# A change to a kernel

A Trainium2 kernel in raw Bass. Each change is traced through the code before it is run; then its result is given, and at the end why.

## The inputs

From the reference program:

~~~python
kernel_name = 'mk_xattn_ffn_d2_seqx_r4_020f58'
~~~

The reference program's inputs, by name, type and shape:

~~~text
x: float32 [4, 512, 512]
ctx_512: float32 [4, 512, 128]
L0_xattn_W_k: float32 [128, 128]
L0_xattn_b_k: float32 [128]
L0_xattn_ln_gamma: float32 [512]
L0_xattn_ln_beta: float32 [512]
L0_ffn_rn_pre1: float32 [512]
L0_ffn_rn_pre2: float32 [512]
L0_ffn_rn_post1: float32 [512]
L0_ffn_rn_post2: float32 [512]
L0_ffn_rn_post: float32 [512]
L0_ffn_w_gate: float32 [512, 2048]
L0_ffn_w_up: float32 [512, 2048]
L0_ffn_w_down: float32 [2048, 512]
L0_ffn_router_w: float32 [512, 8]
L0_ffn_router_scale: float32 [512]
L0_ffn_per_expert_scale: float32 [8]
L0_ffn_we_gate: float32 [8, 512, 256]
L0_ffn_we_up: float32 [8, 512, 256]
L0_ffn_we_down: float32 [8, 256, 512]
L1_xattn_q_norm_w: float32 [512]
L1_xattn_k_norm_w: float32 [128]
L1_xattn_w_out: float32 [512, 512]
L1_ffn_w_gate: float32 [2048, 512]
L1_ffn_w_up: float32 [2048, 512]
L1_ffn_w_down: float32 [512, 2048]
~~~

## The kernel

This version passes the check below. Parts that the changes do not touch are left out, as marked.

~~~python
from contextlib import ExitStack
import concourse.bass as bass
from concourse import mybir
ALU = mybir.AluOpType
ACT = mybir.ActivationFunctionType
AX = mybir.AxisListType
F32 = mybir.dt.float32
F32R = mybir.dt.float32r
BF16 = mybir.dt.bfloat16
P = 128
CREDIT = 2
LEAD = 4
def two_layers(nc, x_in, ctx_in, ctxT_in, wkT_in, bk_in, gamma_in, beta_in, ffn_w_in, rn_pre_in, rn_post_in,
              router_in, router_scale_in, expert_scale_in, q_w_in, k_w_in, woT_in, cos_in, sin_in, out):
    B, S, D = x_in.shape
    C = ctx_in.shape[2]
    NT = B * S // P
    TB = S // P
    KD = D // P
    NH = 16
    NG = 4
    HG = NH // NG
    HD = D // NH
    E = router_in.shape[1]
    HT = ffn_w_in.shape[0] // 3
    STEPS = HT * B
    SIM_SCALE = float(D) ** -0.5
    HEAD_SCALE = float(HD) ** -0.5
    ST = 3 * HD
    ctx = ExitStack()
    with ctx:
        def sem(name):
            return ctx.enter_context(nc.semaphore(name))
        def sb(name, shape, dt=F32, scope=None):
            return (scope or ctx).enter_context(nc.sbuf_tensor(name, shape, dt))
        ps = ctx.enter_context(nc.psum_tensor("ps", [P, 8, 512], F32))
        x = sb("x", [P, NT, D])
        ident = sb("ident", [P, P])
# ... lines 39 to 60 left out
        pv, psd, py, pz, rr = (sb("p_" + n, [P, 2, NT]) for n in ("v", "sd", "y", "z", "r"))
# ... lines 62 to 79 left out
        KT = sb("KT", [ST, B * NG, S], F32R)
# ... lines 81 to 131 left out
        QT = sb("QT", [ST, TB, HG, NG, P], F32R, b_scope)
        V = sb("V", [P, NT, C], F32, b_scope)
# ... lines 134 to 141 left out
        qa = sb("qa", [P, 2, D], F32, k_scope)
        qb = sb("qb", [P, 2, D], F32, k_scope)
        th = sb("th", [P, 2, D], F32R, k_scope)
        tl = sb("tl", [P, 2, D], F32R, k_scope)
        k_scope.close()
        Pr = sb("Pr", [P, 2, HG, S], F32, b_scope)
        PT = sb("PT", [P, 4, HG * P], F32, b_scope)
# ... lines 149 to 158 left out
        x_dram = nc.dram_tensor("x_dram", (P, NT, D), F32, kind="Internal").ap()
        ka_dram = nc.dram_tensor("ka_dram", (P, NT, C), F32, kind="Internal").ap()
        w_dram = nc.dram_tensor("w_dram", (2, P, TB, D), F32, kind="Internal").ap()
        q_dram = nc.dram_tensor("q_dram", (2, NT, P, D), F32R, kind="Internal").ap()
        k_dram = nc.dram_tensor("k_dram", (2, B, P, S), F32R, kind="Internal").ap()
        aff_dram = nc.dram_tensor("aff_dram", (E, NT * P), F32, kind="Internal").ap()
        def sems(*names):
            return [sem(n) for n in names]
# ... lines 167 to 188 left out
        squares_ready, g_parts, g_sum, g_added = sems("squares_ready", "g_parts", "g_sum", "g_added")
# ... lines 190 to 196 left out
        u_ready, qa_ready, qb_ready, qs_ready, q_turned, q_high, q_low = sems(
            "u_ready", "qa_ready", "qb_ready", "qs_ready", "q_turned", "q_high", "q_low")
        k_stored, kt_loaded, rows_scaled = sems("k_stored", "kt_loaded", "rows_scaled")
        q_high_stored = sems("q_high_stored0", "q_high_stored1")
        q_low_stored = sems("q_low_stored0", "q_low_stored1")
# ... lines 202 to 208 left out
        ENGINES = 5
        LN_EPS, RMS0_EPS, RMS1_EPS = 1e-5, 1e-6, 1e-5
        NU, LAG = TB * NG, 3
        def unit(n):
            return n % NU // NG, n % NG, n // NU
# ... lines 214 to 234 left out
        WAITING = [(LAG - 2, 0), (LAG - 1, 0)]
        FIRST = units_order(range(LAG), [], False)
        BODY = units_order(range(LAG, NU + LAG), WAITING, False)
        LAST = units_order(range(LAG, NU), WAITING, True)
        KEYS = [(n, kt) for n in range(NU + LAG) for kt in range(unit(n)[0] + 1)]
        PER_SEQ = TB * (TB + 1) // 2 * NG
        ACT_KEYS = [k for k in KEYS if k[1] % 2 == 0]
        DVE_KEYS = [k for k in KEYS if k[1] % 2 == 1]
        ACT_PER_SEQ, DVE_PER_SEQ = (sum(k[0] < NU for k in keys) for keys in (ACT_KEYS, DVE_KEYS))
        def bank_of(steps, i):
            before = 0 if steps is FIRST else LAG
            return 4 + (before + sum(s_[0] in ("turn", "project") for s_ in steps[:i])) % 2
        def count(b, per_seq, k):
            return b * per_seq + (k + LEAD)
        def end_of_unit(n, kt):
            return kt == unit(n)[0]
        NORMS = [(0, 0), (0, 1), (0, 2), (1, 0), (0, 3), (1, 1), (1, 2), (1, 3)]
        def row_no(k, b, i):
            return NORMS.index((k, b)) * TB + i
        def G_KINDS(b):
            return slice(0 if b + 1 < B else 1, 2 if b >= 0 else 1)
        def KINDS(b):
            return slice(0 if b + 1 < B else min(b - B + 2, 2), min(b + 2, 3))
        def end_phase(eng, n):
            eng.drain().then_inc(phase_done, 1)
            eng.wait_ge(phase_done, ENGINES * n)
        def step_no(part, i, j):
            return i * (2 * B) + (part * STEPS + j)
        def next_tile(part, i, j, chain_end):
            k = j // B + 1
            if j % B == 0:
                return None
            if isinstance(i, int) and 2 * i + k >= HT:
                if chain_end:
                    return None
                return part + 1, i * 2 + (part * HT + k), k % 2
            return part, i * 2 + (part * HT + k), k % 2
        @block.sync
        def _(sp):
# ... lines 274 to 296 left out
            def stream(part, i):
                for q in range(2):
                    sp.wait_ge(w_low, i * 6 + 3 * (part * HT + q + 1))
                    load(raw[:, q, :, :], ffn_w_in[bass.ds(i * 2 + (part * HT + q + 2), 1)].rearrange("o p m n -> p (o m) n")).then_inc(w_loaded[q], 16)
# ... lines 301 to 323 left out
            def residual_rows(t):
                if t < NT:
                    sp.wait_ge(g_added, t - TB + 1)
                    load(xr[:, t % TB, :], x_dram[:, t, :]).then_inc(xr_loaded[t % TB], 16)
            for b in range(B):
                sp.wait_ge(k_high, b + 1)
                load(k_dram[0, b].bitcast(F32), th[:, b % 2, :].bitcast(F32)).then_inc(k_stored, 16)
                sp.wait_ge(k_low, b + 1)
                load(k_dram[1, b].bitcast(F32), tl[:, b % 2, :].bitcast(F32)).then_inc(k_stored, 16)
                sp.wait_ge(k_stored, 32 * (b + 1))
                sp.sem_inc(k_spun, 1)
            for t in range(TB, 2 * TB):
                residual_rows(t)
            for t in range(NT):
                residual_rows(t + 2 * TB)
                sp.wait_ge(q_high, t + 1)
                load(q_dram[0, t].bitcast(F32), th[:, t % 2, :].bitcast(F32)).then_inc(q_high_stored[t % 2], 16)
                sp.wait_ge(q_low, t + 1)
                load(q_dram[1, t].bitcast(F32), tl[:, t % 2, :].bitcast(F32)).then_inc(q_low_stored[t % 2], 16)
            for q in range(2):
                sp.wait_ge(q_high_stored[q], 16 * (NT // 2))
# ... lines 345 to 357 left out
        def _(pool):
            chained = [0]
            def link(ins):
                chained[0] += 1
                ins.then_inc(pool_chain, 1)
                pool.wait_ge(pool_chain, chained[0])
# ... lines 364 to 377 left out
            nc.gpsimd.iota(desc[:, :], pattern=[[-1, E]], base=E, channel_multiplier=0,
                           allow_small_or_imprecise_dtypes=True).then_inc(consts_ready, 1)
            nc.gpsimd.memset(accD[:, :, :], 0.0).then_inc(acc_zero, 1)
            pool.wait_ge(x_spilled, 16)
# ... lines 382 to 384 left out
            def heads(a):
                return a.rearrange("p (h c) -> p h c", c=HD)
            def halves_swapped(out_, in_, table):
                mul(out=heads(out_)[:, :, 0:H2], in0=heads(in_)[:, :, H2:HD], in1=heads(table)[:, :, 0:H2], op=ALU.mult)
                return mul(out=heads(out_)[:, :, H2:HD], in0=heads(in_)[:, :, 0:H2], in1=heads(table)[:, :, H2:HD], op=ALU.mult)
            def times_table(out_, w_, table, t):
                n = out_.shape[-1] // HD
                return mul(out=heads(out_), in0=heads(w_), in1=table[:, t:t + 1, :].broadcast_to((P, n, HD)), op=ALU.mult)
# ... lines 393 to 430 left out
            def sum_parts(t):
                pool.wait_ge(g_parts, t + 1)
                mul(out=accD[:, t, :], in0=ta[:, t % TB, :], in1=tb[:, t % TB, :], op=ALU.add).then_inc(g_sum, 1)
            def query_sine(t):
                pool.wait_ge(u_ready, t + 1)
                if t >= 2:
                    pool.wait_ge(q_turned, t - 1)
                halves_swapped(qb[:, t % 2, :], u[:, t % TB, :], wsin[:, t % TB, :]).then_inc(qb_ready, 1)
            def load_queries(t, q_tile):
                for r, part in enumerate((0, 1, 0)):
                    fetch(QT[r * HD:(r + 1) * HD, t, :, :, :].rearrange("c h g n -> c h (g n)"),
                          q_tile(part).rearrange("(h c) m -> c h m", c=HD)).then_inc(qt_loaded[t], 16)
            def first_queries(t):
                pool.wait_ge(q_high_stored[t % 2], 16 * (t // 2 + 1))
                pool.wait_ge(q_low_stored[t % 2], 16 * (t // 2 + 1))
                load_queries(t, lambda part: q_dram[part, t])
# ... lines 447 to 449 left out
            for b in range(-1, B):
                for i in range(TB):
# ... lines 452 to 455 left out
                    if b == B - 1 and i == 0:
                        pool.wait_ge(g_added, NT)
                        pool.wait_ge(k_spun, B)
                        for r, part in enumerate((0, 0, 1)):
# ... lines 460 to 470 left out
        def _(pe):
            mm, turn = nc.tensor.matmul, nc.tensor.transpose
            def three(out_ap, ah, al, bh, bl, start, stop):
                mm(out_ap, ah, bh, start=start, stop=False)
                mm(out_ap, ah, bl, start=False, stop=False)
                return mm(out_ap, al, bh, start=False, stop=stop)
            def prep(k):
                for t in range(NT):
                    pe.wait_ge(xn_ready, NT * k + t + 1)
                    if t >= 2:
                        pe.wait_ge(xt_low, NT * k + t - 1)
                    for d in range(KD):
                        last = turn(ps[:, t % 2, d * P:(d + 1) * P], xn[:, t % 2, d * P:(d + 1) * P], ident[:, :])
                    last.then_inc(xt_turned, 1)
            def gate_up(part, i, j):
                s = step_no(part, i, j)
                w, q, b = j // B % 2, j % 2, j % B
                bs = slice(b * S, (b + 1) * S)
                if j % B == 0:
                    pe.wait_ge(w_low, i * 6 + (3 * (part * HT + j // B) + 2))
                pe.wait_ge(hid_low, s + (CREDIT - 1))
                for m, done in ((0, gate_done), (1, up_done)):
                    for d in range(KD):
                        dsl = slice(d * P, (d + 1) * P)
                        last = three(ps[:, 2 * m + q, :], wh[:, w, m, dsl], wl[:, w, m, dsl], xTh[:, d, bs], xTl[:, d, bs], d == 0, d == KD - 1)
                    last.then_inc(done, 1)
            def down(part, i, j):
                s = step_no(part, i, j)
                w, q = j // B % 2, j % 2
                if j % B == 0:
                    pe.wait_ge(w_low, i * 6 + (3 * (part * HT + j // B) + 3))
                pe.wait_ge(hid_low, s + (CREDIT + 1))
                pe.wait_ge(acc_added, s + CREDIT)
                for t in range(TB):
                    tsl = slice(t * P, (t + 1) * P)
                    last = three(ps[:, 4 + t, :], hidh[:, q, tsl], hidl[:, q, tsl], wh[:, w, 2, :], wl[:, w, 2, :], True, True)
                last.then_inc(out_done, 1)
            def ffn(part, chain_start, chain_end):
                if chain_start and part:
                    gate_up(part, 0, 0)
                with pe.Fori(0, HT // 2 - 1) as i:
                    for j in range(2 * B):
                        gate_up(part, i, j + 1)
                        down(part, i, j)
                for j in range(2 * B):
                    if j < 2 * B - 1 or not chain_end:
                        gate_up(part, HT // 2 - 1, j + 1)
                    down(part, HT // 2 - 1, j)
# ... lines 519 to 522 left out
            def project_context(b):
                pe.wait_ge(ctx_low, b + 1)
                three(ps[:, 2, :], wkh[:, :], wkl[:, :], cTh[:, :], cTl[:, :], True, True).then_inc(kv_done, 1)
                pe.wait_ge(kv_biased, b + 1)
                if b:
                    pe.wait_ge(kv_low, b)
                for j in range(TB):
                    last = turn(ps[:, 3, j * P:(j + 1) * P], kvf[:, j * P:(j + 1) * P], ident[:, :])
                last.then_inc(kv_turned, 1)
            def turn_rows(k, b):
                for i in range(TB):
                    m = row_no(k, b, i)
                    pe.wait_ge(xn_ready, m + 1)
                    if m >= 2:
                        pe.wait_ge(xt_low, m - 1)
                    for d in range(KD):
                        last = turn(ps[:, m % 2, d * P:(d + 1) * P], xn[:, m % 2, d * P:(d + 1) * P], ident[:, :])
                    last.then_inc(xt_turned, 1)
            def similarities(b):
# ... lines 542 to 548 left out
                for i in range(TB):
                    if b:
                        pe.wait_ge(a_scaled, TB * (b - 1) + i + 1)
                    isl = slice(i * P, (i + 1) * P)
                    three(ps[:, 4 + i, :], oTh[:, isl], oTl[:, isl], kvTh[:, b, :], kvTl[:, b, :], True, True).then_inc(sim_done, 1)
            project_context(0)
            turn_rows(0, 0)
# ... lines 556 to 565 left out
            def logits(b):
                bs = slice(b * S, (b + 1) * S)
                pe.wait_ge(xt_low, row_no(1, b, TB - 1) + 1)
                for d in range(KD):
                    last = three(ps[0:E, 4 + b, :], rwh[:, d, :], rwl[:, d, :], xTh[:, d, bs], xTl[:, d, bs], d == 0, d == KD - 1)
                last.then_inc(lg_done, 1)
# ... lines 572 to 575 left out
            for t in range(NT):
                last = turn(ps[:, 3, t * E:(t + 1) * E], lgT[:, t // TB, t % TB * P:(t % TB + 1) * P], ident[0:E, 0:E])
            last.then_inc(lg_turned, 1)
            gate_up(0, 0, 0)
            pe.wait_ge(aff_ready, 1)
            for t in range(NT):
                last = turn(ps[0:E, 4 + t // TB, t % TB * P:(t % TB + 1) * P], lg[:, t, :], ident[:, :])
            last.then_inc(aff_turned, 1)
            pe.wait_ge(aff_copied, 1)
            ffn(0, True, False)
            ffn(1, False, True)
            end_phase(pe, 2)
            pe.wait_ge(v_loaded, 32)
            for b in range(B):
                if b >= 2:
                    pe.wait_ge(k_low, b - 1)
                for t in range(TB):
                    last = turn(ps[:, b % 2, t * P:(t + 1) * P], ka[:, b * TB + t, :], ident[:, :])
                last.then_inc(k_turned, 1)
            pe.wait_ge(k_low, B)
            for t in range(NT):
                pe.wait_ge(qa_ready, t + 1)
                pe.wait_ge(qb_ready, t + 1)
                if t >= 2:
                    pe.wait_ge(q_low, t - 1)
                for d in range(KD):
                    dsl = slice(d * P, (d + 1) * P)
                    mm(ps[:, t % 2, dsl], qa[:, t % 2, dsl], ident[:, :], start=True, stop=False)
                    last = mm(ps[:, t % 2, dsl], qb[:, t % 2, dsl], ident[:, :], start=False, stop=True)
                last.then_inc(q_turned, 1)
            end_phase(pe, 3)
            def scores(b, n, hp):
                qt, g, db = unit(n)
                L = max(256, (qt + 1) * P)
                pe.wait_ge(exp_done, b * (2 * NU) + (2 * (n - 1) + hp + 1 + LEAD))
                if g == 0 and hp == 0:
                    pe.wait_ge(qt_loaded[qt], b * 48 + 48 * (db + 1))
                for h in (2 * hp, 2 * hp + 1):
                    mm(ps[:, h, 0:L], QT[:, qt, h, g, :],
                       KT[:, bass.ds(b * NG + (db * NG + g), 1), 0:L].rearrange("p o n -> p (o n)"), start=True, stop=True)
                    last = mm(ps[:, h, qt * P:(qt + 1) * P], identb[:, :], maskb[:, :], start=False, stop=True, skip_group_check=True)
                last.then_inc(s_done, 1)
            def bank_free(b, steps, i):
                users = [s_ for s_ in steps[:i] if s_[0] in ("turn", "project")]
                if len(users) >= 2:
                    kind, n, kt = users[-2]
                    if kind == "project":
                        pe.wait_ge(proj_added, count(b, TB, n + 1))
                    else:
                        wait_copied(b, n, kt)
                elif steps is not FIRST:
                    wait_copied(b, LAG - 1, 0)
                    pe.wait_ge(proj_added, count(b, TB, 0))
            def wait_copied(b, n, kt):
                if kt % 2:
                    pe.wait_ge(p_copied_dve, count(b, DVE_PER_SEQ, DVE_KEYS.index((n, kt)) + 1))
                else:
                    pe.wait_ge(p_copied_act, count(b, ACT_PER_SEQ, ACT_KEYS.index((n, kt)) + 1))
            def turn_p(b, n, kt, bank):
                if kt == 0:
                    pe.wait_ge(exp_done, count(b, 2 * NU, 2 * n + 2))
                for h in range(HG):
                    last = turn(ps[:, bank, h * P:(h + 1) * P], Pr[:, n % 2, h, kt * P:(kt + 1) * P], ident[:, :])
                last.then_inc(p_turned, 1)
            def values(b, n, kt):
# ... lines 641 to 646 left out
                for h in range(HG):
                    last = mm(ps[h * HD:(h + 1) * HD, 6 + n % 2, 0:P], Vb[:, kt, g * HD:(g + 1) * HD],
                              PT[:, KEYS.index((n, kt)) % 4, h * P:(h + 1) * P], start=(kt == 0), stop=end_of_unit(n, kt))
                last.then_inc(pv_done, 1)
                if end_of_unit(n, kt):
                    pe.wait_ge(rinv_ready, count(b, NU, n + 1))
                    turn(ps[:, 6 + n % 2, P:2 * P], rE[:, n % 4, :, :].rearrange("p h c -> p (h c)"), ident[:, :]).then_inc(o_done, 1)
            def project(b, qt, bank):
                pe.wait_ge(attn_low, count(b, TB, qt + 1))
                for g in range(NG):
                    last = three(ps[:, bank, :], aTh[:, qt % 2, g, :], aTl[:, qt % 2, g, :], woh[:, g, :], wol[:, g, :], g == 0, g == NG - 1)
                last.then_inc(proj_done, 1)
            def attend(b, steps):
                for i, (kind, n, k) in enumerate(steps):
                    if kind == "scores":
                        scores(b, n, k)
                    elif kind == "values":
                        values(b, n, k)
                    elif kind == "turn":
                        bank_free(b, steps, i)
                        turn_p(b, n, k, bank_of(steps, i))
                    elif kind == "project":
                        bank_free(b, steps, i)
                        project(b, n, bank_of(steps, i))
# ... lines 671 to 679 left out
            pe.wait_ge(xt_low, 3 * NT)
            ffn(2, True, True)
        @block.scalar
        def _(act):
            func = nc.scalar.activation
            chained, roots = [0], [0]
            def link(ins):
                chained[0] += 1
                ins.then_inc(act_chain, 1)
                act.wait_ge(act_chain, chained[0])
            def root():
                roots[0] += 1
                act.wait_ge(root_asked, roots[0])
                func(sd[:, :], vv[:, :], ACT.Sqrt).then_inc(root_done, 1)
            def prep(k):
                root()
                for t in range(NT):
                    act.wait_ge(xt_turned, NT * k + t + 1)
                    func(xTh[:, :, t * P:(t + 1) * P], ps[:, t % 2, :].rearrange("p (k n) -> p k n", k=KD), ACT.Copy).then_inc(xt_high, 1)
            def split_high(part, T, w, m):
                if m == 0:
                    act.wait_ge(out_done, T * B + (CREDIT - B))
                if part < 2 and m < 2:
                    for d in range(KD):
                        dsl = slice(d * P, (d + 1) * P)
                        last = func(wh[:, w, m, dsl], raw[:, w, m, dsl], ACT.Copy, scale=rnp[:, part, d:d + 1])
                else:
                    last = func(wh[:, w, m, :], raw[:, w, m, :], ACT.Copy)
                last.then_inc(w_high, 1)
            def step(part, i, j, chain_end):
# ... lines 710 to 720 left out
                act.wait_ge(out_done, s + (CREDIT - 1))
                func(hidh[:, q, :], hid[:, q, :], ACT.Copy).then_inc(hid_high, 1)
            def ffn(part, chain_start, chain_end):
                if chain_start and part:
# ... lines 725 to 740 left out
            def squares(k, a, t):
                link(func(xn[:, k, :], a[:, t, :], ACT.Square, accum_out=ssq[:, k, t:t + 1]))
            def expert_squares(b):
                act.wait_ge(acc_added, 2 * STEPS - B + b + 1 + CREDIT)
                for t in range(b * TB, (b + 1) * TB):
                    squares(1, accM, t)
            def first_split(m):
                if m < 2:
                    for d in range(KD):
                        dsl = slice(d * P, (d + 1) * P)
                        last = func(wh[:, 0, m, dsl], raw[:, 0, m, dsl], ACT.Copy, scale=rnp[:, 0, d:d + 1])
                else:
                    last = func(wh[:, 0, m, :], raw[:, 0, m, :], ACT.Copy)
                last.then_inc(w_high, 1)
            def a_root(kinds):
                roots[0] += 1
                act.wait_ge(root_asked, roots[0])
                func(a_sd[:, kinds, :], a_vv[:, kinds, :], ACT.Sqrt).then_inc(root_done, 1)
                act.wait_ge(rows_ready, roots[0])
            def g_root(b):
                kinds = G_KINDS(b)
                roots[0] += 1
                act.wait_ge(root_asked, roots[0])
                func(a_sd[:, kinds, :], a_vv[:, kinds, :], ACT.Sqrt).then_inc(root_done, 1)
                g_turns[0] += 1
                act.wait_ge(g_scaled, g_turns[0])
            g_turns = [0]
            def project_context(b):
                act.wait_ge(ctxT_loaded, 16 * (b + 1))
                if b:
                    act.wait_ge(kv_done, b)
                func(cTh[:, :], cT32[:, :], ACT.Copy).then_inc(ctx_high, 1)
                act.wait_ge(kv_done, b + 1)
                if b:
# ... lines 775 to 777 left out
                act.wait_ge(kv_biased, b + 1)
                func(kvTh[:, b, :], kvf[:, :], ACT.Copy).then_inc(kvT_high, 1)
                act.wait_ge(kv_turned, b + 1)
                func(kvh[:, TB * b:TB * (b + 1), :], ps[:, 3, :].rearrange("p (j c) -> p j c", c=C), ACT.Copy).then_inc(kv_high, 1)
            def normed_row(k, b, i):
                m, t = row_no(k, b, i), TB * b + i
                if m >= 2:
                    act.wait_ge(xt_turned, m - 1)
                func(xn[:, m % 2, :], x[:, t, :], ACT.Identity, bias=a_nmr[:, 2 * k, i:i + 1], scale=a_rs[:, 2 * k, i:i + 1]).then_inc(xn_ready, 1)
            def row_high(k, b, i):
                m, t = row_no(k, b, i), TB * b + i
                act.wait_ge(xt_turned, m + 1)
                if k:
                    act.wait_ge(pkv_done, b + 1)
                func(xTh[:, :, t * P:(t + 1) * P], ps[:, m % 2, :].rearrange("p (k n) -> p k n", k=KD), ACT.Copy).then_inc(xt_high, 1)
            def products_high(b):
                act.wait_ge(pkv_done, b + 1)
                if b:
                    act.wait_ge(sim_done, TB * b)
                func(oTh[:, :], ps[:, 2, :], ACT.Copy).then_inc(pkv_high, 1)
            def scaled(t):
                i = t % TB
                act.wait_ge(sim_done, t + 1)
                if t >= TB:
                    act.wait_ge(a_weighed, t - TB + 1)
                func(va[:, i, :], ps[:, 4 + i, :], ACT.Identity, bias=a_nmr[:, 1, i:i + 1], scale=a_rs[:, 1, i:i + 1]).then_inc(a_scaled, 1)
            def exponential(t):
                act.wait_ge(a_max, t + 1)
                if t >= TB:
                    act.wait_ge(a_added, t - TB + 1)
                func(vc[:, t % TB, :], vb[:, t % TB, :], ACT.Exp, bias=nma[:, t:t + 1], accum_out=sma[:, t:t + 1]).then_inc(a_exp, 1)
            def norm_rows(k, b, before=None):
                for i in range(TB):
                    if before:
                        before(i)
                    normed_row(k, b, i)
                    if i:
                        row_high(k, b, i - 1)
                row_high(k, b, TB - 1)
            act.wait_ge(wk_loaded, 32)
            func(wkh[:, :], wk32[:, :], ACT.Copy).then_inc(wk_high, 1)
            project_context(0)
            a_root(KINDS(-1))
# ... lines 821 to 842 left out
            act.wait_ge(rw_scaled, 1)
            func(rwh[:, :, :], rws[:, :, :], ACT.Copy).then_inc(rw_high, 1)
            end_phase(act, 1)
            a_root(KINDS(B))
# ... lines 847 to 851 left out
            for b in range(B):
                act.wait_ge(lg_done, b + 1)
                func(lgT[:, b, :], ps[0:E, 4 + b, :], ACT.Copy).then_inc(lg_copied, 1)
            act.wait_ge(aff_asked, 1)
            func(key[:, :, :], lg2[:, :, :], ACT.Exp).then_inc(aff_exp, 1)
            act.wait_ge(aff_turned, 1)
            func(lgT, ps[0:E, 4:8, :], ACT.Copy).then_inc(aff_copied, 1)
            ffn(0, True, False)
            ffn(1, False, True)
            end_phase(act, 2)
            roots[0] += 1
            act.wait_ge(root_asked, roots[0])
            func(psd[:, :, :], pv[:, :, :], ACT.Sqrt).then_inc(root_done, 1)
            def sum_squares(t):
                act.wait_ge(g_sum, t + 1)
                if t:
                    act.wait_ge(sum_squared, t)
                func(sq[:, :], accD[:, t, :], ACT.Square, accum_out=ssq[:, 2, t:t + 1]).then_inc(sum_squared, 1)
            def query_row(t):
                if t >= TB:
                    act.wait_ge(qa_ready, t - TB + 1)
                    act.wait_ge(qb_ready, t - TB + 1)
                func(u[:, t % TB, :], x[:, t, :], ACT.Identity, bias=a_nmr[:, 1, t % TB:t % TB + 1],
                     scale=a_rs[:, 1, t % TB:t % TB + 1]).then_inc(u_ready, 1)
            def query_high(t):
                act.wait_ge(q_turned, t + 1)
                if t >= 2:
                    act.wait_ge(q_high_stored[t % 2], 16 * (t // 2))
                func(th[:, t % 2, :], ps[:, t % 2, :], ACT.Copy).then_inc(q_high, 1)
            for i in range(TB):
                sum_squares(i)
            def keys_high(b):
                if b == 0:
                    act.wait_ge(wo_loaded, 16)
                    func(woh[:, :, :], wo32[:, :, :], ACT.Copy).then_inc(wo_high, 1)
                if b < B:
                    act.wait_ge(k_turned, b + 1)
                    if b >= 2:
                        act.wait_ge(k_spun, b - 1)
                    func(th[:, b % 2, :], ps[:, b % 2, :], ACT.Copy).then_inc(k_high, 1)
            for b in range(-1, B):
                if b == 0:
                    act.wait_ge(wo_low, 1)
                    act.wait_ge(k_spun, B)
                g_root(b)
                for i in range(TB + 1):
                    if b >= 0 and i < TB:
                        query_row(b * TB + i)
                    if b >= 0 and i:
                        query_high(b * TB + i - 1)
                    if b + 2 < B and i:
                        sum_squares((b + 2) * TB + i - 1)
                    if b == -1:
                        keys_high(i)
            for s_ in (exp_done, attn_high, p_copied_act, rt_copied):
                act.sem_inc(s_, LEAD)
            end_phase(act, 3)
            def exponential(b, n, hp):
                act.wait_ge(min_ready, count(b, 2 * NU, 2 * n + hp + 1))
                if hp == 0:
                    act.wait_ge(p_turned, count(b, PER_SEQ, KEYS.index((n - 1, 0)) if n else 0))
                    act.wait_ge(rinv_ready, count(b, NU, n - 3))
                for h in (2 * hp, 2 * hp + 1):
                    last = func(Pr[:, n % 2, h, 0:(unit(n)[0] + 1) * P], ps[:, h, 0:(unit(n)[0] + 1) * P], ACT.Exp,
                                bias=mnb[:, n % 2, h:h + 1], scale=-1.0, accum_out=smb[:, n % 4, h:h + 1])
                last.then_inc(exp_done, 1)
            def copy_p(b, n, kt, bank):
                act.wait_ge(p_turned, count(b, PER_SEQ, KEYS.index((n, kt)) + 1))
                act.wait_ge(pv_done, count(b, PER_SEQ, KEYS.index((n, kt)) - 3))
                func(PT[:, KEYS.index((n, kt)) % 4, :], ps[:, bank, :], ACT.Copy).then_inc(p_copied_act, 1)
            def copy_inverses(b, n):
                act.wait_ge(o_done, count(b, NU, n + 1))
                act.wait_ge(attn_ready, count(b, NU, n - 1))
                func(rT[:, n % 2, :], ps[:, 6 + n % 2, P:2 * P], ACT.Copy).then_inc(rt_copied, 1)
            def attend(b, steps):
                due, finished = [], []
                for i, (kind, n, k) in enumerate(steps):
# ... lines 929 to 943 left out
                    elif kind == "split":
# ... lines 945 to 947 left out
                        act.wait_ge(proj_done, count(b, TB, n - 1))
                        func(aTh[:, n % 2, :, :], aT[:, n % 2, :, :], ACT.Copy).then_inc(attn_high, 1)
            exponential(0, 0, 0)
            exponential(0, 0, 1)
# ... lines 952 to 956 left out
            prep(2)
            ffn(2, True, True)
        @block.vector
        def _(dve):
            V_ = nc.vector
            chained, roots = [0], [0]
            def link(ins):
                chained[0] += 1
                ins.then_inc(dve_chain, 1)
                dve.wait_ge(dve_chain, chained[0])
            def newton(dst, v, root, y, z):
                roots[0] += 1
                dve.sem_inc(root_asked, 1)
                dve.wait_ge(root_done, roots[0])
                link(V_.reciprocal(y, root))
                link(V_.tensor_tensor(out=z, in0=y, in1=y, op=ALU.mult))
                link(V_.tensor_tensor(out=z, in0=z, in1=v, op=ALU.mult))
                link(V_.tensor_scalar(z, z, -0.5, 1.5, ALU.mult, ALU.add))
                link(V_.tensor_tensor(out=dst, in0=y, in1=z, op=ALU.mult))
            def rsqrt(dst):
                newton(dst, vv[:, :], sd[:, :], r0[:, :], r1[:, :])
# ... lines 978 to 991 left out
            def deviations(mul, add, factor=None):
                for t in range(NT):
                    last = V_.bn_aggr(mv[:, t, :], bst[:, t, :])
                link(last)
                link(V_.tensor_scalar(vv[:, :], mv[:, :, 1], mul, add, ALU.mult, ALU.add))
                rsqrt(rs[:, :])
                if factor is not None:
                    link(V_.tensor_scalar(rs[:, :], rs[:, :], factor, None, ALU.mult))
                link(V_.scalar_tensor_tensor(out=nmr[:, :], in0=mv[:, :, 0], scalar=-1.0, in1=rs[:, :], op0=ALU.mult, op1=ALU.mult))
            def x_stats(arrivals=None):
                for t in range(NT):
                    if arrivals and t % TB == 0:
                        dve.wait_ge(arrivals[t // TB], 16)
                    last = V_.bn_stats(bst[:, t, :], x[:, t, :])
                link(last)
            def prep(k):
                def low(t):
                    dve.wait_ge(xt_high, NT * k + t + 1)
                    V_.tensor_tensor(out=xTl[:, :, t * P:(t + 1) * P], in0=ps[:, t % 2, :].rearrange("p (k n) -> p k n", k=KD),
                                     in1=xTh[:, :, t * P:(t + 1) * P].bitcast(F32), op=ALU.subtract).then_inc(xt_low, 1)
                for t in range(NT):
                    if t >= 2:
                        dve.wait_ge(xt_turned, NT * k + t - 1)
                    V_.tensor_scalar(xn[:, t % 2, :], x[:, t, :], mv[:, t, 0:1], rs[:, t:t + 1], ALU.subtract, ALU.mult).then_inc(xn_ready, 1)
                    if t >= 1:
                        low(t - 1)
                low(NT - 1)
            def split_low(part, T, w, m):
                dve.wait_ge(w_high, T * 3 + (m + 1))
                if part < 2 and m < 2:
                    for d in range(KD):
                        dsl = slice(d * P, (d + 1) * P)
                        last = V_.scalar_tensor_tensor(out=wl[:, w, m, dsl], in0=raw[:, w, m, dsl], scalar=rnp[:, part, d:d + 1],
                                                       in1=wh[:, w, m, dsl].bitcast(F32), op0=ALU.mult, op1=ALU.subtract)
                else:
                    last = V_.tensor_tensor(out=wl[:, w, m, :], in0=raw[:, w, m, :], in1=wh[:, w, m, :].bitcast(F32), op=ALU.subtract)
                last.then_inc(w_low, 1)
            def hidden(part, i, j, nxt):
# ... lines 1030 to 1041 left out
                dve.wait_ge(hid_high, s + 1)
                V_.tensor_tensor(out=hidl[:, q, :], in0=hid[:, q, :], in1=hidh[:, q, :].bitcast(F32), op=ALU.subtract).then_inc(hid_low, 1)
            def add(part, i, j):
                s, b = step_no(part, i, j), j % B
                acc = (accD, accM, x)[part][:, TB * b:TB * (b + 1), :]
                dve.wait_ge(out_done, s + (CREDIT + 1))
                dve.wait_ge(acc_added, s + (CREDIT - 1))
                V_.tensor_tensor(out=acc, in0=acc, in1=ps[:, 4:8, :], op=ALU.add).then_inc(acc_added, 1)
# ... lines 1050 to 1071 left out
            def project_context(b):
                dve.wait_ge(ctx_high, b + 1)
                V_.tensor_tensor(out=cTl[:, :], in0=cT32[:, :], in1=cTh[:, :].bitcast(F32), op=ALU.subtract).then_inc(ctx_low, 1)
                dve.wait_ge(kvT_high, b + 1)
                V_.tensor_tensor(out=kvTl[:, b, :], in0=kvf[:, :], in1=kvTh[:, b, :].bitcast(F32), op=ALU.subtract).then_inc(kvT_low, 1)
                dve.wait_ge(kv_high, b + 1)
                V_.tensor_tensor(out=kvl[:, TB * b:TB * (b + 1), :], in0=ps[:, 3, :].rearrange("p (j c) -> p j c", c=C),
                                 in1=kvh[:, TB * b:TB * (b + 1), :].bitcast(F32), op=ALU.subtract).then_inc(kv_low, 1)
            def row_stats(k, b):
                for i in range(TB):
                    V_.bn_stats(a_bst[:, 2 * k, i, :], x[:, TB * b + i, :])
            def row_low(k, b, i):
                m, t = row_no(k, b, i), TB * b + i
                dve.wait_ge(xt_high, m + 1)
                V_.tensor_tensor(out=xTl[:, :, t * P:(t + 1) * P], in0=ps[:, m % 2, :].rearrange("p (k n) -> p k n", k=KD),
                                 in1=xTh[:, :, t * P:(t + 1) * P].bitcast(F32), op=ALU.subtract).then_inc(xt_low, 1)
            def products_low(b):
                dve.wait_ge(pkv_high, b + 1)
                V_.tensor_tensor(out=oTl[:, :], in0=ps[:, 2, :], in1=oTh[:, :].bitcast(F32), op=ALU.subtract).then_inc(pkv_low, 1)
            def weighed(t):
                i = t % TB
                dve.wait_ge(a_weighed, t + 1)
                link(V_.tensor_tensor_reduce(vb[:, i, :], vb[:, i, :], betaB[:, :], 1.0, -3.0e38, ALU.add, ALU.max, mxa[:, t:t + 1]))
                V_.tensor_scalar(nma[:, t:t + 1], mxa[:, t:t + 1], -1.0, None, ALU.mult).then_inc(a_max, 1)
            def residual(t):
                i = t % TB
                dve.wait_ge(a_exp, t + 1)
                link(V_.reciprocal(rca[:, t:t + 1], sma[:, t:t + 1]))
                V_.scalar_tensor_tensor(out=x[:, t, :], in0=vc[:, i, :], scalar=rca[:, t:t + 1], in1=x[:, t, :],
                                        op0=ALU.mult, op1=ALU.add).then_inc(a_added, 1)
# ... lines 1102 to 1140 left out
            dve.wait_ge(rw_high, 1)
            V_.tensor_tensor(out=rwl[:, :, :], in0=rws[:, :, :], in1=rwh[:, :, :].bitcast(F32), op=ALU.subtract).then_inc(rw_low, 1)
            end_phase(dve, 1)
            a_deviations(KINDS(B))
# ... lines 1145 to 1154 left out
            def over_e(a):
                return a.unsqueeze(2).broadcast_to((P, NT, E))
            descB = desc[:, :].unsqueeze(1).broadcast_to((P, NT, E))
            link(V_.tensor_copy(lg[:, :, :], ps[:, 3, 0:NT * E].rearrange("p (t e) -> p t e", e=E)))
            def largest(src, m, oh):
                link(V_.tensor_reduce(m[:, :], src[:, :, :], AX.X, ALU.max))
                link(V_.tensor_tensor(out=key[:, :, :], in0=src[:, :, :], in1=over_e(m[:, :]), op=ALU.is_equal))
                link(V_.tensor_tensor(out=key[:, :, :], in0=key[:, :, :], in1=descB, op=ALU.mult))
                link(V_.tensor_reduce(pk[:, :], key[:, :, :], AX.X, ALU.max))
                link(V_.tensor_tensor(out=oh[:, :, :], in0=key[:, :, :], in1=over_e(pk[:, :]), op=ALU.is_equal))
            largest(lg, m1, oh1)
            link(V_.scalar_tensor_tensor(out=lg2[:, :, :], in0=oh1[:, :, :], scalar=-3.0e38, in1=lg[:, :, :], op0=ALU.mult, op1=ALU.add))
            largest(lg2, m2, oh2)
            V_.tensor_tensor(out=lg2[:, :, :], in0=lg[:, :, :], in1=over_e(m1[:, :]), op=ALU.subtract).then_inc(aff_asked, 1)
            link(V_.tensor_tensor(out=oh1[:, :, :], in0=oh1[:, :, :], in1=oh2[:, :, :], op=ALU.add))
            dve.wait_ge(aff_exp, 1)
            link(V_.tensor_tensor(out=key[:, :, :], in0=key[:, :, :], in1=oh1[:, :, :], op=ALU.mult))
            link(V_.tensor_reduce(m1[:, :], key[:, :, :], AX.X, ALU.add))
            link(V_.reciprocal(m2[:, :], m1[:, :]))
            link(V_.tensor_tensor(out=key[:, :, :], in0=key[:, :, :], in1=over_e(m2[:, :]), op=ALU.mult))
            dve.wait_ge(small_loaded, 96)
            V_.tensor_tensor(out=lg[:, :, :], in0=key[:, :, :], in1=pesB[:, :].unsqueeze(1).broadcast_to((P, NT, E)), op=ALU.mult).then_inc(aff_ready, 1)
            dve.wait_ge(acc_zero, 1)
            ffn(0, True, False)
            dve.wait_ge(acc_zero, 2)
            ffn(1, False, True)
            end_phase(dve, 2)
            for k in range(2):
                last = V_.tensor_scalar(pv[:, k, :], ssq[:, k, :], 1.0 / D, RMS0_EPS, ALU.mult, ALU.add)
            link(last)
            newton(rr[:, :, :], pv[:, :, :], psd[:, :, :], py[:, :, :], pz[:, :, :])
            dve.wait_ge(post_loaded, 48)
            def parts(t):
                if t >= TB:
                    dve.wait_ge(g_sum, t - TB + 1)
                    dve.wait_ge(g_added, t - TB + 1)
                V_.scalar_tensor_tensor(out=ta[:, t % TB, :], in0=accD[:, t, :], scalar=rr[:, 0, t:t + 1], in1=postB[:, 0, :], op0=ALU.mult, op1=ALU.mult)
                V_.scalar_tensor_tensor(out=tb[:, t % TB, :], in0=accM[:, t, :], scalar=rr[:, 1, t:t + 1], in1=postB[:, 1, :],
                                        op0=ALU.mult, op1=ALU.mult).then_inc(g_parts, 1)
            def final(t):
                V_.scalar_tensor_tensor(out=accD[:, t, :], in0=accD[:, t, :], scalar=a_rs[:, 0, t % TB:t % TB + 1], in1=postB[:, 2, :],
                                        op0=ALU.mult, op1=ALU.mult).then_inc(g_final, 1)
            def add_residual(t):
                dve.wait_ge(xr_loaded[t % TB], 16 * (t // TB + 1))
                dve.wait_ge(g_final, t + 1)
                V_.tensor_tensor(out=x[:, t, :], in0=accD[:, t, :], in1=xr[:, t % TB, :], op=ALU.add).then_inc(g_added, 1)
            def new_stats(t):
                dve.wait_ge(g_added, t + 1)
                V_.bn_stats(a_bst[:, 1, t % TB, :], x[:, t, :])
            def query_cosine(t):
                dve.wait_ge(u_ready, t + 1)
                if t >= 2:
                    dve.wait_ge(q_turned, t - 1)
                V_.tensor_tensor(out=qa[:, t % 2, :], in0=u[:, t % TB, :], in1=wcos[:, t % TB, :], op=ALU.mult).then_inc(qa_ready, 1)
            def query_low(t):
                dve.wait_ge(q_high, t + 1)
                if t >= 2:
                    dve.wait_ge(q_low_stored[t % 2], 16 * (t // 2))
                V_.tensor_tensor(out=tl[:, t % 2, :], in0=ps[:, t % 2, :], in1=th[:, t % 2, :].bitcast(F32), op=ALU.subtract).then_inc(q_low, 1)
            def g_deviations(b):
                kinds = G_KINDS(b)
                if b + 1 < B:
                    dve.wait_ge(sum_squared, (b + 2) * TB)
                if b >= 0:
                    for i in range(TB):
                        last = V_.bn_aggr(a_mv[:, 1, i, :], a_bst[:, 1, i, :])
                    link(last)
                    last = V_.tensor_scalar(a_vv[:, 1, :], a_mv[:, 1, :, 1], 1.0 + RMS1_EPS, RMS1_EPS * LN_EPS, ALU.mult, ALU.add)
                if b + 1 < B:
                    last = V_.tensor_scalar(a_vv[:, 0, :], ssq[:, 2, (b + 1) * TB:(b + 2) * TB], 1.0 / D, RMS0_EPS, ALU.mult, ALU.add)
                link(last)
                newton(a_rs[:, kinds, :], a_vv[:, kinds, :], a_sd[:, kinds, :], a_r0[:, kinds, :], a_r1[:, kinds, :])
                if b >= 0:
                    link(V_.scalar_tensor_tensor(out=a_nmr[:, 1, :], in0=a_mv[:, 1, :, 0], scalar=-1.0, in1=a_rs[:, 1, :], op0=ALU.mult, op1=ALU.mult))
                dve.sem_inc(g_scaled, 1)
            for i in range(TB):
                parts(i)
            def keys_low(b):
                if b == 0:
                    dve.wait_ge(wo_high, 1)
                    V_.tensor_tensor(out=wol[:, :, :], in0=wo32[:, :, :], in1=woh[:, :, :].bitcast(F32), op=ALU.subtract).then_inc(wo_low, 1)
                dve.wait_ge(k_high, b + 1)
                if b >= 2:
                    dve.wait_ge(k_spun, b - 1)
                V_.tensor_tensor(out=tl[:, b % 2, :], in0=ps[:, b % 2, :], in1=th[:, b % 2, :].bitcast(F32), op=ALU.subtract).then_inc(k_low, 1)
            for b in range(-1, B):
                g_deviations(b)
                if b == 0:
                    dve.wait_ge(b_loaded, 32)
                    dve.wait_ge(k_spun, B)
                for i in range(TB + 1):
                    if b >= 0 and i < TB:
                        query_cosine(b * TB + i)
                    if b + 1 < B and i < TB:
                        final((b + 1) * TB + i)
                    if b >= 0 and i:
                        query_low(b * TB + i - 1)
                    if b + 1 < B and i < TB:
                        add_residual((b + 1) * TB + i)
                    if b + 2 < B and i < TB:
                        parts((b + 2) * TB + i)
                    if b + 1 < B and i < TB:
                        new_stats((b + 1) * TB + i)
                    if b == -1 and i < TB:
                        keys_low(i)
                dve.drain()
            end_phase(dve, 3)
            def minimum(b, n, hp):
                dve.wait_ge(s_done, count(b, 2 * NU, 2 * n + hp + 1))
                V_.tensor_reduce(mnb[:, n % 2, 2 * hp:2 * hp + 2], ps[:, 2 * hp:2 * hp + 2, 0:(unit(n)[0] + 1) * P], AX.X, ALU.min).then_inc(min_ready, 1)
            def inverse(b, n):
                dve.wait_ge(exp_done, count(b, 2 * NU, 2 * n + 2))
                dve.wait_ge(o_done, count(b, NU, n - 3))
                V_.reciprocal(rcb[:, n % 4, :], smb[:, n % 4, :]).then_inc(recip_done, 1)
            def spread_inverse(b, n):
                dve.wait_ge(recip_done, count(b, NU, n + 1))
                V_.tensor_copy(rE[:, n % 4, :, :], rcb[:, n % 4, :].unsqueeze(2).broadcast_to((P, HG, HD))).then_inc(rinv_ready, 1)
            def normed(b, n):
                qt, g, _ = unit(n)
                if g == 0:
                    dve.wait_ge(attn_low, count(b, TB, n // NG - 1))
                dve.wait_ge(rt_copied, count(b, NU, n + 1))
                V_.tensor_tensor(out=aT[:, qt % 2, g, :], in0=ps[:, 6 + n % 2, 0:P], in1=rT[:, n % 2, :], op=ALU.mult).then_inc(attn_ready, 1)
            def copy_p(b, n, kt, bank):
                dve.wait_ge(p_turned, count(b, PER_SEQ, KEYS.index((n, kt)) + 1))
                dve.wait_ge(pv_done, count(b, PER_SEQ, KEYS.index((n, kt)) - 3))
                V_.tensor_copy(PT[:, KEYS.index((n, kt)) % 4, :], ps[:, bank, :]).then_inc(p_copied_dve, 1)
            def attend(b, steps):
                finished = []
                for i, (kind, n, k) in enumerate(steps):
# ... lines 1285 to 1296 left out
                    elif kind == "turn":
                        if steps is LAST and (n, k) == (NU - 1, 0):
                            inverse(b, n)
                            spread_inverse(b, n)
# ... lines 1301 to 1304 left out
                    elif kind == "split":
# ... lines 1306 to 1308 left out
                        V_.tensor_tensor(out=aTl[:, n % 2, :, :], in0=aT[:, n % 2, :, :], in1=aTh[:, n % 2, :, :].bitcast(F32),
                                         op=ALU.subtract).then_inc(attn_low, 1)
                    elif kind == "project":
                        dve.wait_ge(proj_done, count(b, TB, n + 1))
# ... lines 1313 to 1325 left out
            prep(2)
            ffn(2, True, True)
def kernel(**inputs):
    import numpy as np
    import concourse.bacc as bacc
    from concourse.bass_utils import run_bass_kernel_spmd
    def a(name):
        return np.asarray(inputs[name])
    def tiles(gate, up, down):
        n = down.shape[0] // P
        cols = [w.reshape(-1, P, n, P).transpose(2, 1, 0, 3).reshape(n, P, 1, -1) for w in (gate, up)]
        return np.concatenate([*cols, down.reshape(n, P, 1, -1)], axis=2)
# ... lines 1338 to 1342 left out
    HD, T = 32, 512
# ... lines 1344 to 1347 left out
    def with_halves_swapped(w):
        return np.stack([w, w.reshape(-1, 2, HD // 2)[:, ::-1].reshape(-1)])
    def columns(w):
        return w.reshape(-1, P).T
# ... lines 1352 to 1362 left out
    for name, v in arrays.items():
        v = np.ascontiguousarray(v)
        given[f"in_{name}"] = v
        args.append(nc.dram_tensor(f"in_{name}", v.shape, mybir.dt.from_np(v.dtype), kind="ExternalInput").ap())
    shape = a("x").shape
    out = nc.dram_tensor("out_x", shape, F32, kind="ExternalOutput").ap()
# ... lines 1369 to 1372 left out
~~~

## The check

Each version is built for the chip and then run in the instruction-level simulator with its race detector on. The run must end, and the outputs must be finite and agree with the reference within bounds. A version can fail by a data race, a semaphore race, a deadlock, NaN or inf, wrong values, a read of memory that it has not written, or a refusal by the build. The simulator fills memory that was never written with NaN and refuses most reads of bytes that still belong to an earlier tile. The race detector takes semaphore waits and drains, with what follows from them, as order. Queue order serves between TensorE's matmuls and transposes, except in the row-tile case below; on another engine it does not order a compute instruction's write after an earlier compute instruction's read, whatever the distance. It also counts as data races, when nothing orders them, two engines on one PSUM bank and 32-partition quadrant, reads included; two matmuls from different row tiles of one tiling mode into one bank and quadrant; and two Pool instructions in which different Q7 cores both read or both write the same 16 partitions, the cores being counted from each operand's start partition. A wait on an engine's compute instruction covers its earlier compute instructions. Most reads of SBUF or PSUM bytes last written under another tensor's name are refused, padding included.

## Change 1, to the kernel above

~~~diff
--- before.py
+++ after.py
@@ -596,12 +596,12 @@
             for t in range(NT):
                 pe.wait_ge(qa_ready, t + 1)
                 pe.wait_ge(qb_ready, t + 1)
-                if t >= 2:
-                    pe.wait_ge(q_low, t - 1)
+                if t >= TB:
+                    pe.wait_ge(q_low, t - TB + 1)
                 for d in range(KD):
                     dsl = slice(d * P, (d + 1) * P)
-                    mm(ps[:, t % 2, dsl], qa[:, t % 2, dsl], ident[:, :], start=True, stop=False)
-                    last = mm(ps[:, t % 2, dsl], qb[:, t % 2, dsl], ident[:, :], start=False, stop=True)
+                    mm(ps[:, t % TB, dsl], qa[:, t % 2, dsl], ident[:, :], start=True, stop=False)
+                    last = mm(ps[:, t % TB, dsl], qb[:, t % 2, dsl], ident[:, :], start=False, stop=True)
                 last.then_inc(q_turned, 1)
             end_phase(pe, 3)
             def scores(b, n, hp):
@@ -877,7 +877,8 @@
                 act.wait_ge(q_turned, t + 1)
                 if t >= 2:
                     act.wait_ge(q_high_stored[t % 2], 16 * (t // 2))
-                func(th[:, t % 2, :], ps[:, t % 2, :], ACT.Copy).then_inc(q_high, 1)
+                    act.wait_ge(q_low, t - 1)
+                func(th[:, t % 2, :], ps[:, t % TB, :], ACT.Copy).then_inc(q_high, 1)
             for i in range(TB):
                 sum_squares(i)
             def keys_high(b):
@@ -894,12 +895,12 @@
                     act.wait_ge(wo_low, 1)
                     act.wait_ge(k_spun, B)
                 g_root(b)
-                for i in range(TB + 1):
+                for i in range(TB + 2):
                     if b >= 0 and i < TB:
                         query_row(b * TB + i)
-                    if b >= 0 and i:
-                        query_high(b * TB + i - 1)
-                    if b + 2 < B and i:
+                    if b >= 0 and i >= 2:
+                        query_high(b * TB + i - 2)
+                    if b + 2 < B and 1 <= i <= TB:
                         sum_squares((b + 2) * TB + i - 1)
                     if b == -1:
                         keys_high(i)
@@ -1187,7 +1188,6 @@
             def parts(t):
                 if t >= TB:
                     dve.wait_ge(g_sum, t - TB + 1)
-                    dve.wait_ge(g_added, t - TB + 1)
                 V_.scalar_tensor_tensor(out=ta[:, t % TB, :], in0=accD[:, t, :], scalar=rr[:, 0, t:t + 1], in1=postB[:, 0, :], op0=ALU.mult, op1=ALU.mult)
                 V_.scalar_tensor_tensor(out=tb[:, t % TB, :], in0=accM[:, t, :], scalar=rr[:, 1, t:t + 1], in1=postB[:, 1, :],
                                         op0=ALU.mult, op1=ALU.mult).then_inc(g_parts, 1)
@@ -1210,7 +1210,7 @@
                 dve.wait_ge(q_high, t + 1)
                 if t >= 2:
                     dve.wait_ge(q_low_stored[t % 2], 16 * (t // 2))
-                V_.tensor_tensor(out=tl[:, t % 2, :], in0=ps[:, t % 2, :], in1=th[:, t % 2, :].bitcast(F32), op=ALU.subtract).then_inc(q_low, 1)
+                V_.tensor_tensor(out=tl[:, t % 2, :], in0=ps[:, t % TB, :], in1=th[:, t % 2, :].bitcast(F32), op=ALU.subtract).then_inc(q_low, 1)
             def g_deviations(b):
                 kinds = G_KINDS(b)
                 if b + 1 < B:
@@ -1242,21 +1242,21 @@
                 if b == 0:
                     dve.wait_ge(b_loaded, 32)
                     dve.wait_ge(k_spun, B)
-                for i in range(TB + 1):
+                for i in range(TB + 2):
                     if b >= 0 and i < TB:
                         query_cosine(b * TB + i)
                     if b + 1 < B and i < TB:
                         final((b + 1) * TB + i)
-                    if b >= 0 and i:
-                        query_low(b * TB + i - 1)
-                    if b + 1 < B and i < TB:
-                        add_residual((b + 1) * TB + i)
+                    if b >= 0 and i >= 2:
+                        query_low(b * TB + i - 2)
                     if b + 2 < B and i < TB:
                         parts((b + 2) * TB + i)
                     if b + 1 < B and i < TB:
-                        new_stats((b + 1) * TB + i)
+                        add_residual((b + 1) * TB + i)
                     if b == -1 and i < TB:
                         keys_low(i)
+                    if b + 1 < B and 1 <= i <= TB:
+                        new_stats((b + 1) * TB + i - 1)
                 dve.drain()
             end_phase(dve, 3)
             def minimum(b, n, hp):
~~~

### Trace

1. The hunks, in the diff's order.
 - PE query loop: banks go from `ps[:, t % 2]` to `ps[:, t % TB]`, and the reuse wait becomes `q_low >= t - TB + 1` from t = TB.
 - ACT `query_high`: gains `act.wait_ge(q_low, t - 1)` and reads bank `t % TB`.
 - ACT loop: `range(TB + 2)`, `query_high` lags by two, `sum_squares` keeps 1 <= i <= TB.
 - DVE `parts`: the `g_added` wait goes.
 - DVE `query_low`: reads bank `t % TB`.
 - DVE loop: `range(TB + 2)`, `query_low` lags by two, `parts` precedes `add_residual`, `new_stats` lags by one.

2. Sizes. `NORMS` lists b = 0..3, so B = 4. The NH = 16 and HD = 32 text gives D = 512, and T = 512 gives TB = 4, NT = 16. A bank row is 512 fp32, so `ps[:, t % 4, :]` is banks 0 to 3, one 2 KiB bank each. The operand kinds are unchanged, and no SBUF tensor grows.

3. Are banks 2 and 3 free at t = 2 and 3? Their latest former users are `gate_up` outputs with their DVE reader, all before `end_phase(.., 2)`, where every engine drains and waits for the others. Key transposes use `b % 2`, banks 0 and 1 only, and `pe.wait_ge(k_low, B)` covers those reads. After the loop, `scores` writes banks 0 to 3 only behind `end_phase(pe, 3)`. The banks are free.

4. PE reuse. At t = 4, bank 0 needs `q_low >= 1`, so `query_low(0)` has read it. `query_low(0)` waited `q_high >= 1`, so ACT has read it too. At t = 5 the value is 2, at t = 15 it is 12, which names `query_low(11)`, bank 3. At any moment PE, ACT and DVE on different t within four are on different banks, and for one t they follow q_turned, then q_high, then q_low. No bank conflict.
 Within a bank, each dsl runs start=True on qa and then the add of qb before the next dsl starts. The Trainium skill says a `first_mm` clears written bits over the whole bank but not data, so finished slices survive.

5. qa and qb remain two deep. `query_cosine(t)` and `query_sine(t)` wait `q_turned >= t - 1`, which is the PE reading t - 2. That does not depend on the removed PE wait, so the two slots hold.

6. th[t % 2]. Formerly PE's `q_low >= t - 1` reached ACT through q_turned; that path now gives only t - 3. Can ACT overwrite th while `query_low(t - 2)` reads it? At t = 2 the new line waits `q_low >= 1`, which is `query_low(0)`; at t = 15 it waits 14, `query_low(13)`. The SP store is covered by `q_high_stored[t % 2] >= 16 * (t // 2)`: t = 2 gives 16, t = 15 gives 112, seven stores of odd t. For t = 0 and 1, `act.wait_ge(k_spun, B)` follows k_low and the key stores. The new wait does what the old route did.

7. tl[t % 2]. `query_low(t)` waits `q_low_stored[t % 2]`, and SP stored only after q_low, so the previous write and its read are both ordered. Stores sharing one semaphore never overlap, since the next high or low tile waits for the earlier store. No partial count can satisfy a wait.

8. Removed `g_added` wait in `parts`. What did it guard? `parts(t)` reads accD[t], accM[t], rr and postB, and writes ta and tb slot t % 4. The printed reader of those slots is `sum_parts(t - 4)`, which increments g_sum; `g_sum >= t - 3` remains. `add_residual` touches accD, xr and x, never ta or tb. The wait would also now stand before its own row's increment: at b = -1, i = 0, `parts(4)` would want g_added 1 ahead of `add_residual(0)`. Its removal exposes no printed access.

9. DVE reorder. At b = -1, i = 0: `final(0)`, `parts(4)` (g_sum >= 1, from the four initial `parts`), `add_residual(0)`, `keys_low(0)`. At i = 1: `final(1)`, `parts(5)`, `add_residual(1)`, `keys_low(1)`, `new_stats(0)` with g_added >= 1. At i = 4: only `new_stats(3)`, g_added >= 4. At i = 5 nothing. `dve.drain()` then makes all a_bst writes complete before `g_deviations(0)` runs `bn_aggr`. The a_bst rows were last read by the previous `bn_aggr`, followed by `link(last)`, whose wait covers earlier ones. All four rows are still counted.

10. ACT extra trips at b = -1. `keys_high(4)` and `keys_high(5)` fail `if b < B`, and `if b == 0` does not match, so nothing is emitted. `sum_squares` covers 4..7 at i = 1..4, as before. For b = 0, `query_high(0..3)` falls at i = 2..5. All sixteen rows are produced.

11. Does the longer lag close a cycle? Take b = 0.
 - DVE i = 0: `query_cosine(0)`, `final(4)`, `parts(8)`, `add_residual(4)`, g_added becomes 5.
 - DVE i = 1: `query_cosine(1)`, `parts(9)`, `add_residual(5)`.
 - DVE i = 2: `query_cosine(2)` needs q_turned 1, which needs qa(0) and qb(0). Then `query_low(0)` needs q_high 1.
 - ACT i = 1: `sum_squares(8)` needs DVE's i = 0 part. ACT i = 2: `query_high(0)` needs q_turned 1, then `sum_squares(9)` needs DVE's i = 1 part. Both precede DVE's block.
 - ACT i = 3: `query_high(1)`, then `sum_squares(10)`, whose part follows `query_low(0)`, already satisfiable.
 - ACT i = 4: `query_high(2)` needs q_low 1 and the store of t = 0; DVE i = 2 supplies the first.
 - ACT i = 5: `query_high(3)` needs q_low 2, from DVE i = 3. DVE i = 5 then takes `query_low(3)`.
 No cycle among ACT, DVE and PE.

12. SP in that walk. At t = 0 `residual_rows(8)` waits g_added 5, given at DVE i = 0; t = 1, 2, 3 want 6, 7, 8, from i = 1, 2, 3. Store 0 then needs q_low 1 at DVE i = 2, and its completion is wanted only at `query_high(2)` and `query_low(2)`, i = 4. At b = 1, `add_residual(8)` wants the load SP issued at t = 0. At b = 2, `add_residual(12)` wants the load at SP t = 4, which follows store 3 and g_added 9, both reached by DVE i = 0 of b = 1. From t = 8 no residual is loaded. SP cannot be stuck.

13. Block boundary. `g_deviations(1)` waits sum_squared 12, from ACT i = 4 of b = 0, after `query_high(2)`; its needs are met by DVE i = 2. ACT's `g_root(1)` comes after `query_high(3)`, which DVE i = 5 also waits for. New a_rs and a_nmr are written after root_done, which follows every earlier `query_row`. At b = 3 only queries remain, and PE t = 15 needs q_low 12 from b = 2.

14. Pool's loop calls are partly left out. Would a two-step lag block it in `first_queries`? Its waits are for stores 0..3. Even placed one trip behind `query_sine`, `first_queries(0)` needs only qb(0), part sum 8 and steps already walked; `query_low(0)` does not need Pool's i = 1 work. The KT wait `g_added >= NT` is met at the end of DVE's b = 2. The printed lines show no cycle; the unseen ones are not guessed.

15. Weighing. The riskiest new access is ACT's write to th[t % 2] without PE's old two-deep gate, and `act.wait_ge(q_low, t - 1)` closes it. The dropped `g_added` wait leaves `g_sum` covering ta and tb. Banks, counts and the lagged order close on the printed lines; some doubt remains for Pool's unseen calls. The forecast is a pass.

Verdict before the run: it passes the check (chance of passing: 90 in 100).

### Result

The version passed the check.

## Why change 1 passed

A near version failed with a data race:

~~~text
RaceCondition: Single-core race (core 0)
WRITE(th) without proper synchronization with prior op READ(th) which is DVE instruction #1192, but this WRITE is only synchronized with DVE instructions through #1190.
Prior Instruction I-8361 : DVE TensorTensor wait:S[q_low_stored0]>=64 out=[dt.float32r@tl_set:[[1024, 128], [1, 512]]] in=[dt.float32@ps_set:[[4096, 128], [1, 512]], dt.float32@th_set:[[1024, 128], [1, 512]]] op=AluOpType.subtract  update:S[q_low]++1
Current Instruction I-6005 : ACT Activation wait:S[q_high_stored0]>=80 out=[dt.float32r@th_set:[[1024, 128], [1, 512]]] in=[dt.float32@ps_set+1024:[[4096, 128], [1, 512]], 0, 1, 0] func=ActivationFunctionType.Copy  update:S[q_high]++1
~~~

From that version to this one:

~~~diff
--- before.py
+++ after.py
@@ -878,4 +878,5 @@
                 if t >= 2:
                     act.wait_ge(q_high_stored[t % 2], 16 * (t // 2))
+                    act.wait_ge(q_low, t - 1)
                 func(th[:, t % 2, :], ps[:, t % TB, :], ACT.Copy).then_inc(q_high, 1)
             for i in range(TB):
~~~

The easiest place to break was ACT's write of `th[:, t % 2, :]` in `query_high(t)`, against DVE's read of that slot in `query_low(t - 2)`. Before the change, PE's `pe.wait_ge(q_low, t - 1)` carried that order to ACT through `q_turned`. Four banks relax it to `t - TB + 1`, which reaches only `query_low(t - 4)`; `qa_ready` adds DVE's work through `query_cosine(t)`. With the lag of two, `query_cosine(t)` stands before `query_low(t - 2)` in the same trip at i = 2 and 3. `q_high_stored` covers only the store's read.

The near version lacks `act.wait_ge(q_low, t - 1)`. In its message the writer waits for 80, so t = 10, reading bank 2 (`ps_set+1024`); the reader waits for 64, so t = 8. Order ends at DVE #1190, and the read is #1192. Code order makes these likely `query_cosine(10)`, `final(14)` and `query_low(8)`.

For b = 0 and 1 an earlier `sum_squares` likely supplied order, since its `parts` follows that `query_low`; at b = 2 neither runs. The new line waits for `q_low >= 9` at t = 10, which is `query_low(8)`. The check's statement decides: semaphore waits and drains count as order.

On a chip. No chip run of this version is shown, and a pass in the simulator leaves that open.

The trace in hindsight. The forecast was right. Step 6 decided it: it saw that the two-deep order on `th` had lost its PE route and closed it with the new `q_low` wait, the very line the near version lacks. One word in step 12 is too strong: store 0's completion is not wanted "only" at `query_high(2)` and `query_low(2)`, since `first_queries(0)` waits for it too, as step 14 then allows; Step 6 did not work out that `query_cosine(t)` now precedes `query_low(t - 2)` at i = 2 and 3, nor why the exposure first shows at t = 10. Step 14 rested on left-out Pool calls, for instance "Even placed one trip behind"; the pass settles for the simulator that the longer lag closes no cycle there. It also settles the removed `g_added` wait in `parts` and the bank reuse, in the simulator only.

To carry over. When a PSUM rotation is deepened and its reuse wait relaxed, check each shallower SBUF buffer that the old wait also ordered, here the two slots of `th`, and redo the count after the consumer's lag changes.
